# A change to a kernel

A Trainium2 kernel in raw Bass. Each change is traced through the code before it is run; then its result is given, and at the end why.

## The inputs

From the reference program:

~~~python
kernel_name = 'mk_vit_tower_d1_tok_img256_r4_9e0397'
~~~

The reference program's inputs, by name, type and shape:

~~~text
x: float32 [64, 128, 64, 3]
L0_tok_ln0_g: float32 [192]
L0_tok_ln0_b: float32 [192]
L0_tok_ln1_g: float32 [128]
L0_tok_ln1_b: float32 [128]
L0_tok_conv1_w: float32 [128, 128, 5, 3]
L0_tok_conv1_b: float32 [128]
L0_tok_conv2_w: float32 [128, 128, 5, 2]
L0_tok_conv2_b: float32 [128]
L0_tok_conv3_w: float32 [256, 128, 5, 2]
L0_tok_conv3_b: float32 [256]
L0_tok_out_w: float32 [128, 64]
L0_tok_out_b: float32 [64]
L0_attn_wqv_w: float32 [1536, 64]
L0_attn_wqv_b: float32 [1536]
L0_attn_wk: float32 [8, 64]
L0_attn_fanin_w: float32 [64, 64]
L0_attn_fanin_b: float32 [64]
L0_ffn_router_w: float32 [32, 64]
L0_ffn_router_b: float32 [32]
L0_ffn_W1: float32 [32, 64, 16]
L0_ffn_b1: float32 [32, 16]
L0_ffn_W2: float32 [32, 16, 64]
L0_ffn_b2: float32 [32, 64]
~~~

## The kernel

This version passes the check below. Parts that the changes do not touch are left out, as marked.

~~~python
from contextlib import ExitStack
import concourse.bass as bass
from concourse import mybir
F32 = mybir.dt.float32
BF16 = mybir.dt.bfloat16
ALU = mybir.AluOpType
ACT = mybir.ActivationFunctionType
AX = mybir.AxisListType
T = 128
J = 64
LAT = 64
HEADS = 8
HW = HEADS * LAT
E, HID = 32, 16
# ... lines 15 to 18 left out
BLOCK = 16
BLOCKS = LAT // BLOCK
TERMS = 6
ROWS = TERMS * BLOCK
HALF = HW // 2
# ... lines 24 to 27 left out
PLACES = 3
# ... lines 29 to 40 left out
SHARED_LAST = {8: (0, 2, 4, 6), 9: (0, 2), 10: (0, 1), 11: (0, 2), 12: (0, 3, 6), 13: (2, 4, 6), 14: (0, 2, 4), 15: (0, 3)}
D_BEFORE = [sum(not shared(x) for x in range(s)) for s in range(SLOTS + 1)]
A_BEFORE = [sum(shared(x) for x in range(s)) for s in range(SLOTS + 1)]
class Steps:
    def __init__(self, names):
        self.names = names.split()
# ... lines 47 to 57 stand in the diff
NORM_ACT = Steps("x0 x1 turned0 turned")
HAND_ACT = Steps("xT hx")
X_POOL = Steps("rest1 part3")
X_ACT = Steps("part1 part2")
K_ACT = Steps("kT")
K_PE = Steps("kT")
Q_PE = Steps("q")
Q_ACT = Steps("qpart1 qfull qpart2")
Q_POOL = Steps("qrest1 qpart3")
AT_PE = Steps("vf vb turna turnb pv")
AT_ACT = Steps("vf vb exp0 exp1 exp2 exp3 exp4 exp5 exp6 exp7 turneda turnedb half tanh")
AT_POOL = Steps("scalea scaleb")
AT_DVE = Steps("rden sum gate")
EX_PE = Steps("fan turn route turnoh hida hidb out back")
EX_DVE = Steps("h2 stat0 stat1 wait aggr0 aggr1 max rev0 rev1 max2 noh result")
EX_POOL = Steps("var rstd mean shift")
EX_ACT = Steps("x0 x1 turned0 turned noh oh relua relub relu0 relu")
def spread(slot, at, length, count):
    return [n for n in range(count) if at + n * length // count == slot]
KQ0 = dict(kT=18, q=13, q_len=0, qpart1=14, qrest1=14, qpart2=32, qpart3=39)
KQ1 = dict(kT=13, q=8, q_len=6, qpart1=11, qrest1=27, qpart2=41, qpart3=42)
KQ_AT = (KQ0, KQ1)
AT0 = dict(vf=0, vb=5, v_len=0, turn_len=0, exp=27, exp_len=0, rden=30, scale=35, scale_len=9, turna=40, turnb=43,
           pv=46, pv_len=8, half=51, sum=53, tanh=59, gate=60)
AT1 = dict(vf=3, vb=5, v_len=0, turn_len=0, exp=25, exp_len=4, rden=38, scale=33, scale_len=19, turna=43, turnb=45,
           pv=51, pv_len=3, half=52, sum=54, tanh=55, gate=60)
AT_AT = (AT0, AT1)
SECOND = 66
EX_AT = dict(fan=62, h2=62, rstd=61, x=65, turn=67, route=74, pick=76, turnoh=82, hida=87, hidb=89, hid_len=0, out=92,
# ... lines 87 to 94 stand in the diff
LEAD_TAIL = 0
WEIGH = (2, 3)
WARM = 40
def lead_in(first, second, norm, kq, between=None):
    n, k = NORM_AT, KQ_AT[0]
    now = [0, 0]
    def run(job, *slots):
        for x in dict.fromkeys(slots):
# ... lines 103 to 109 left out
    for row, (first_to, second_to) in enumerate(LEAD_IN):
        run_to(row, first_to, second_to)
    run(norm, n["stat"], n["rstd"], n["x"])
    run_to(-1, SLOTS, LEAD_LAST[0])
    run(norm, n["turn"], n["turn"] + 1)
# ... lines 115 to 123 left out
def vit_tower(nc, a, out):
# ... lines 125 to 127 left out
    def last(i):
        return isinstance(i, int) and i == PAIRS - 1
# ... lines 130 to 141 left out
    with ExitStack() as ctx:
        def sb(name, shape, dt=F32):
            return ctx.enter_context(nc.sbuf_tensor(name, shape, dt))
        def sem(name):
            return ctx.enter_context(nc.semaphore(name))
        ident = sb("ident", [T, T])
        ident_b = sb("ident_b", [T, T], BF16)
        ln0g = sb("ln0g", [T, 3 * J])
# ... lines 150 to 164 stand in the diff
        wfan = sb("wfan", [T, LAT])
        wroute = sb("wroute", [T, E])
        we1 = sb("we1", [T, E * HID])
        we2 = sb("we2", [T, 4, 2, LAT])
        be2 = sb("be2", [T, 2, LAT])
        rank = sb("rank", [T, 2, E])
        half = sb("half", [T, 2])
        small = sb("small", [T, 2])
        minus = sb("minus", [T, 2])
        one = sb("one", [T, 1])
        still = sb("still", [T, 2 * T], BF16)
        still_act = sb("still_act", [T, 1])
        xin = sb("xin", [T, 2, 3 * J])
# ... lines 178 to 191 stand in the diff
        x1T_late = sb("x1T_late", [T, 2 * T])
        hx = sb("hx", [T, 2, LAT])
        hx_late = sb("hx_late", [T, 2, LAT])
        xrest = sb("xrest", [T, 2 * LAT])
        xparts = sb("xparts", [T, 2 * BLOCKS, TERMS, BLOCK], BF16)
        kT = sb("kT", [T, 2, BLOCKS, T], BF16)
# ... lines 198 to 207 left out
        S = sb("S", [T, 2, HEADS, T + 1])
        P = sb("P", [T, HEADS, 2, T])
# ... lines 210 to 224 left out
        result = sb("result", [T, 2, LAT])
        psU = ctx.enter_context(nc.psum_tensor("psU", [T, PLACES, BLOCKS, SB, BLOCK], F32))
        psC = ctx.enter_context(nc.psum_tensor("psC", [T, 512], F32))
        psZ = ctx.enter_context(nc.psum_tensor("psZ", [T, 512], F32))
        psZb = psZ[:, :].bitcast(BF16)
        psL = psU[:, PLACES - 1, BLOCKS // 2:BLOCKS].rearrange("p m s w -> p (m s w)")
        loaded_norm = sem("loaded_norm")
        loaded_conv1 = sem("loaded_conv1")
        loaded_keys = sem("loaded_keys")
        loaded_conv2 = sem("loaded_conv2")
        loaded = sem("loaded")
        stilled = sem("stilled")
        ready = sem("ready")
# ... lines 238 to 243 stand in the diff
        made = sem("made")
        d_done = sem("d_done")
        a_abs = sem("a_abs")
        a_paired = sem("a_paired")
        a_half = [sem(f"a_half{n}") for n in range(GROUPS)]
        a_tree = sem("a_tree")
        a_done = sem("a_done")
        lead_pe, lead_act, lead_dve, lead_pool = (sem("lead_" + e) for e in ("pe", "act", "dve", "pool"))
        tok_pe, tok_act, tok_dve, tok_pool = (sem("tok_" + e) for e in ("pe", "act", "dve", "pool"))
        norm_pe, norm_act, norm_dve, norm_pool = (sem("norm_" + e) for e in ("pe", "act", "dve", "pool"))
        hand_act = sem("hand_act")
        parts_act, parts_pool = (sem("parts_" + e) for e in ("act", "pool"))
        keys_pe, keys_act = (sem("keys_" + e) for e in ("pe", "act"))
        pattern_made = sem("pattern_made")
        queries_pe, queries_act, queries_pool = (sem("queries_" + e) for e in ("pe", "act", "pool"))
        at_pe, at_act, at_dve, at_pool = (sem("at_" + e) for e in ("pe", "act", "dve", "pool"))
        ex_pe, ex_act, ex_dve, ex_pool = (sem("ex_" + e) for e in ("pe", "act", "dve", "pool"))
        for_norm = [(ln0g, a["ln0g"]), (ln0b, a["ln0b"])]
        for_conv1 = [(w1, a["w1"]), (b1, a["b1"])]
# ... lines 263 to 276 stand in the diff
            prologue()
            iteration(0, late=False)
            with eng.Fori(1, PAIRS - 2) as i:
                iteration(i)
            iteration(PAIRS - 2, tokens=False)
            iteration(PAIRS - 1, tokens=False, ahead=False)
            epilogue()
        @block.sync
        def _(sp):
            sp.dma_start(xin[:, :, :], x_v[:, 0:2, :]).then_inc(x_in, 16)
            for dst, src in for_norm:
                sp.dma_start(dst[:], src).then_inc(loaded_norm, 16)
            for dst, src in for_conv1:
                sp.dma_start(dst[:], src).then_inc(loaded_conv1, 16)
            for dst, src in for_keys:
                sp.dma_start(dst[:], src).then_inc(loaded_keys, 16)
            def load_x(p):
                if isinstance(p, int) and p == 1:
                    sp.wait_ge(lead_act, TOK_ACT.after(0, "copy"))
                else:
                    sp.wait_ge(tok_act, TOK_ACT.after(p - 2, "copy"))
                sp.dma_start(xin[:, :, :], x_v[:, bass.ds(2 * p, 2), :]).then_inc(x_in, 16)
            def load_flat(b, half):
                c, n = half // 2, half % HALVES
                for part in range(3):
                    sp.dma_start(flat[96 + part:97 + part, n, :, :],
                                 qparts[SB * c:SB * c + SB, b, part, HALF * (half % 2):HALF * (half % 2) + HALF]) \
                        .then_inc(flat_in[n], 16)
            def store(p):
                sp.wait_ge(ex_dve, EX_DVE.after(p, "result"))
                sp.dma_start(out_v[:, bass.ds(2 * p, 2), :], result[:, :, :]).then_inc(stored, 16)
            def prologue():
                load_x(1)
# ... lines 310 to 316 stand in the diff
                load_x(2)
                sp.wait_ge(pattern_made, 15)
                for n in range(HALVES):
                    heads = slice(n % 2 * 4, n % 2 * 4 + 4)
                    sp.dma_start(flat[0:ROWS, n],
                                 pattern[0:ROWS, heads].rearrange("p h m w -> p (h m w)").unsqueeze(1)
                                 .broadcast_to([ROWS, SB, HALF])).then_inc(filled, 16)
                sp.wait_ge(queries_pool, Q_POOL.after(0, "qpart3"))
                for half in range(HALVES):
                    load_flat(0, half)
            def iteration(i, late=True, more=True, ahead=True):
                for j in range(4 * CHUNKS):
                    half = j + HALVES
                    if half < 4 * CHUNKS or ahead:
                        sp.wait_ge(made, SLOTS * i + 4 * (j + 1))
# ... lines 332 to 336 left out
            def epilogue():
                store(PAIRS - 1)
                sp.wait_ge(stored, 16 * PAIRS)
# ... lines 340 to 348 left out
        def _(pe):
# ... lines 350 to 354 left out
            def unit(i, slot):
# ... lines 356 to 358 left out
                if slot == PLACES - 1 and isinstance(i, int) and i == 0:
                    pe.wait_ge(lead_dve, TOK_DVE.after(0, "h"))
# ... lines 361 to 377 left out
                for m in range(BLOCKS):
                    lo = hd % 4 * LAT + m * BLOCK
                    mm = nc.tensor.matmul(psU[:, slot % PLACES, m], kT[0:ROWS + 3, b, m, :],
                                          flat[0:ROWS + 3, half % HALVES, :, lo:lo + BLOCK], start=True, stop=True)
                mm.then_inc(made, 1)
            def tok(p, slot, z=psC, by_pe=tok_pe, by_act=tok_act, by_dve=tok_dve):
                q = max(p - 1, 0) if isinstance(p, int) else p - 1
                for n in spread(slot, TOK_AT["conv1"], TOK_AT["len1"], 15):
                    dy, m = n // 3, n % 3
                    dx, o, w0, wn = ((1, 0, 0, 3), (0, 1, 0, 2), (2, 0, 1, 2))[m]
                    if n == 0:
                        pe.wait_ge(by_dve, TOK_DVE.after(q, "shifta1"))
                    o_v = z[:, 0:6 * J].rearrange("p (b j w) -> p b j w", b=2, w=3)
                    mm = nc.tensor.matmul(o_v[:, :, :, o:o + wn], w1[:, 3 * dy + dx, :],
                                          c1in[:, :, dy:dy + J, w0:w0 + wn], start=(n == 0), stop=(n == 14))
                    if n == 14:
                        mm.then_inc(by_pe, 1)
                for n in spread(slot, TOK_AT["conv2"], TOK_AT["len2"], 10):
                    if n == 0:
                        pe.wait_ge(by_dve, TOK_DVE.after(q, "shiftb1"))
                    dy, dx = n // 2, n % 2
                    mm = nc.tensor.matmul(z[:, 0:4 * J].rearrange("p (b j w) -> p b j w", b=2, w=2),
                                          w2[:, n, :], c2in[:, :, dy:dy + J, dx:dx + 2],
# ... lines 401 to 427 stand in the diff
                    take_bank(norm_act, NORM_ACT.after(p, "turned"))
                    pe.wait_ge(norm_act, NORM_ACT.after(p, "x1"))
                    nc.tensor.transpose(psZ[:, 0:T], x1[:, :, :].rearrange("p b w -> p (b w)"),
                                        ident[:, :]).then_inc(norm_pe, 1)
            def kq(p, b, slot):
                g = 2 * p + b
                if slot == KQ_AT[b]["kT"]:
                    take_bank(keys_act, K_ACT.after(g, "kT"))
                    pe.wait_ge(parts_pool, X_POOL.after(p, "part3"))
                    for m in range(BLOCKS):
                        mm = nc.tensor.transpose(
                            psZb[0:ROWS, m * T:m * T + T],
                            xparts[:, BLOCKS * b + m, :, :].rearrange("p a w -> p (a w)"), ident_b[:, :])
                    mm.then_inc(keys_pe, 1)
                for m in spread(slot, KQ_AT[b]["q"], KQ_AT[b]["q_len"], 2):
                    if m == 0:
                        take_bank(queries_act, Q_ACT.after(g, "qfull"))
                        pe.wait_ge(norm_act, NORM_ACT.after(p, "turned"))
                    mm = nc.tensor.matmul(psZ[:, m * HALF:m * HALF + HALF], x1T[0:65, b * T:b * T + T],
                                          wqv[0:65, m * HALF:m * HALF + HALF], start=True, stop=True)
                    if m == 1:
                        mm.then_inc(queries_pe, 1)
            def attend(p, b, slot, other=None):
                g = 2 * p + b
                for n, name in enumerate(("vf", "vb")):
                    for m in spread(slot, AT_AT[b][name], AT_AT[b]["v_len"], 2):
# ... lines 454 to 457 left out
                        mm = nc.tensor.matmul(psZ[:, m * HALF:m * HALF + HALF], x1T_late[0:65, b * T:b * T + T],
                                              wqv[0:65, lo:lo + HALF], start=True, stop=True)
                        if m == 1:
                            mm.then_inc(at_pe, 1)
                for n, name in enumerate(("turna", "turnb")):
                    z = other if n == 1 and other is not None else psZ
                    for m in spread(slot, AT_AT[b][name], AT_AT[b]["turn_len"], 4):
# ... lines 465 to 470 left out
                        mm = nc.tensor.transpose(z[:, m * T:m * T + T], P[:, 4 * n + m, 0, :], ident[:, :])
                        if m == 3:
                            mm.then_inc(at_pe, 1)
                for n in spread(slot, AT_AT[b]["pv"], AT_AT[b]["pv_len"], HEADS):
# ... lines 475 to 479 left out
                    mm = nc.tensor.matmul(psZ[:, 0:2 * T], v[:, n, :, :].rearrange("p a w -> p (a w)"),
# ... lines 481 to 484 left out
            def experts(p, slot, other=None):
                if slot == EX_AT["fan"]:
                    take_bank(ex_dve, EX_DVE.after(p, "h2"))
                    pe.wait_ge(at_dve, AT_DVE.after(2 * p + 1, "gate"))
                    for b in range(2):
                        mm = nc.tensor.matmul(psZ[:, b * LAT:b * LAT + LAT], gT[0:65, b, :], wfan[0:65, :],
# ... lines 491 to 497 left out
                if slot == EX_AT["route"]:
                    take_bank(ex_dve, EX_DVE.after(p, "noh"))
                    for b in range(2):
                        mm = nc.tensor.matmul(psZ[:, b * E:b * E + E], xa[0:65, b * T:b * T + T], wroute[0:65, :],
                                              start=True, stop=True)
                    mm.then_inc(ex_pe, 1)
                if slot == EX_AT["turnoh"]:
                    take_bank(ex_act, EX_ACT.after(p, "oh"))
                    for b in range(2):
                        mm = nc.tensor.transpose(psZ[0:E, b * T:b * T + T], noh[:, b, :], ident[:, :])
                    mm.then_inc(ex_pe, 1)
                for n, name in enumerate(("hida", "hidb")):
                    z = other if n == 1 and other is not None else psZ
                    for m in spread(slot, EX_AT[name], EX_AT["hid_len"], 2):
# ... lines 512 to 514 left out
                        mm = nc.tensor.matmul(z[:, m * 256:m * 256 + 256], we1[:, q * T:q * T + T], xa[:, :],
                                              start=True, stop=True)
                        if m == 1:
                            mm.then_inc(ex_pe, 1)
                for q in spread(slot, EX_AT["out"], EX_AT["out_len"], 5):
# ... lines 520 to 523 left out
                    mm = nc.tensor.matmul(psZ[:, 0:256], (be2[:, :, :] if q == 4 else we2[:, q, :, :]).rearrange("p a w -> p (a w)"),
                                          ohT[:, :] if q == 4 else hT[:, q, :], start=(q == 0), stop=(q == 4))
                    if q == 4:
                        mm.then_inc(ex_pe, 1)
                if slot == EX_AT["back"]:
                    take_bank(ex_dve, EX_DVE.after(p, "result"))
                    nc.tensor.transpose(psZ[:, 0:2 * LAT], fT[:, :], ident[:, :]).then_inc(ex_pe, 1)
            def prologue():
# ... lines 532 to 534 left out
                def first(s):
                    if s == TOK_AT["conv1"]:
                        pe.wait_ge(loaded_conv1, 16 * len(for_conv1))
                    if s == TOK_AT["conv2"]:
                        pe.wait_ge(loaded_conv2, 16 * len(for_conv2))
                    if s == TOK_AT["conv3"]:
# ... lines 541 to 546 stand in the diff
                if not isinstance(i, int) or i > 0:
                    bank[0] = (at_dve, AT_DVE.after(2 * i - 2, "gate"))
                for s in range(SLOTS):
                    unit(i, s)
                    if late:
                        attend(i - 1, 1, s)
# ... lines 553 to 577 left out
        def _(act):
            def unit(i, slot):
# ... lines 580 to 584 left out
                if u == 0 and not (isinstance(i, int) and i == 0 and c < GROUPS):
# ... lines 586 to 588 left out
            def tok(p, slot, z=psC, by_pe=tok_pe, by_act=tok_act, by_dve=tok_dve, by_pool=tok_pool):
                q = max(p - 1, 0) if isinstance(p, int) else p - 1
                if slot == TOK_AT["copy"]:
                    act.wait_ge(x_in, 16 * (p + 1))
                    if not (isinstance(p, int) and p < 2):
                        act.wait_ge(tok_dve, TOK_DVE.after(p - 2, "h"))
                    nc.scalar.activation(z[:, 0:6 * J], xin[:, :, :].rearrange("p b f -> p (b f)"),
                                         ACT.Copy).then_inc(by_act, 1)
                if slot == TOK_AT["conv1"] + TOK_AT["len1"]:
                    act.wait_ge(by_pe, TOK_PE.after(q, "conv1"))
                    nc.scalar.activation(z[:, 0:6 * J], z[:, 0:6 * J], ACT.Relu,
                                         bias=b1[:, 0:1]).then_inc(by_act, 1)
                if slot == TOK_AT["conv2"] + TOK_AT["len2"]:
                    act.wait_ge(by_pe, TOK_PE.after(q, "conv2"))
                    nc.scalar.activation(z[:, 0:4 * J], z[:, 0:4 * J], ACT.Relu,
# ... lines 604 to 626 stand in the diff
                    if not (isinstance(p, int) and p == 0):
                        act.wait_ge(parts_pool, X_POOL.after(p - 1, "rest1"))
                    for b in range(2):
                        nc.scalar.activation(x1[:, b, :], h[:, b, :], ACT.Identity, bias=nmr["n"][:, b:b + 1],
                                             scale=rstd["n"][:, b:b + 1]).then_inc(norm_act, 1)
                xs = x1[:, :, :].rearrange("p b (m w) -> p (b m) w", w=BLOCK).unsqueeze(2)
                rs = xrest[:, :].rearrange("p (m w) -> p m w", w=BLOCK).unsqueeze(2)
                if slot == NORM_AT["part1"]:
                    act.wait_ge(norm_act, NORM_ACT.after(p, "x1"))
                    if not (isinstance(p, int) and p == 0):
# ... lines 637 to 643 left out
                if slot == NORM_AT["turn"] + 1:
                    act.wait_ge(norm_pe, NORM_PE.after(p, "turn"))
                    if not (isinstance(p, int) and p == 0):
# ... lines 647 to 650 left out
            def hand(p, slot):
                if slot == HAND_AT["xT"]:
                    if not (isinstance(p, int) and p == 0):
                        act.wait_ge(at_pe, AT_PE.after(2 * p - 1, "vb"))
                    act.wait_ge(norm_act, NORM_ACT.after(p, "turned"))
                    nc.scalar.activation(x1T_late[0:LAT, :], x1T[0:LAT, :], ACT.Copy).then_inc(hand_act, 1)
# ... lines 657 to 709 left out
            def experts(p, slot, other=None):
                if slot == EX_AT["x"]:
                    act.wait_ge(ex_pool, EX_POOL.after(p, "shift"))
                    for b in range(2):
                        nc.scalar.activation(x2[:, b, :], h2[:, b, :], ACT.Identity, bias=nmr["e"][:, b:b + 1],
                                             scale=rstd["e"][:, b:b + 1]).then_inc(ex_act, 1)
# ... lines 716 to 720 left out
                if slot == EX_AT["turnoh"] + 1:
                    act.wait_ge(ex_pe, EX_PE.after(p, "turnoh"))
                    nc.scalar.activation(xa[96:128, :], psZ[0:E, 0:2 * T], ACT.Copy).then_inc(ex_act, 1)
                    nc.scalar.activation(ohT[0:E, :], psZ[0:E, 0:2 * T], ACT.Identity, bias=one[0:E, 0:1],
                                         scale=-1.0).then_inc(ex_act, 1)
# ... lines 726 to 767 left out
        def _(dve):
# ... lines 769 to 778 left out
            def last_adds(i, slot):
# ... lines 780 to 784 left out
                nc.vector.tensor_reduce(S[:, b, heads[0]:heads[-1] + 1:heads[1] - heads[0], SB * c:SB * c + SB],
                                        absd[:, c % GROUPS, 0, 0:len(heads), 0:SB * BLOCK]
                                        .rearrange("p u (s w) -> p u s w", w=BLOCK)[:, :, :, 0:WIDTH[slot // HEADS]],
                                        AX.X, ALU.add).then_inc(a_done, 1)
# ... lines 789 to 792 left out
            def stats(x, name, sm, after):
                for b in range(2):
                    nc.vector.bn_stats(st[name][:, b, :], x[:, b, :]).then_inc(sm, 1)
                dve.wait_ge(sm, after("stat1"))
                dve.sem_inc(sm, 1)
                for b in range(2):
                    nc.vector.bn_aggr(mv[name][:, b, :], st[name][:, b, :]).then_inc(sm, 1)
            def affine(name, g, bb, dst, n, q, z, by_dve, by_pool, lead=None):
                dve.wait_ge(by_dve, TOK_DVE.after(q, f"aggr{name}1"))
                for b in range(2):
                    y = z[:, b * n:b * n + n]
                    nc.vector.scalar_tensor_tensor(y, y, mv[name][:, b, 0:1], g[:, :],
                                                   ALU.subtract, ALU.mult).then_inc(by_dve, 1)
                if lead:
                    lead("conv%d" % ("abc".index(name) + 1))
# ... lines 808 to 813 stand in the diff
            def tok(p, slot, z=psC, by_pe=tok_pe, by_act=tok_act, by_dve=tok_dve, by_pool=tok_pool):
                q = max(p - 1, 0) if isinstance(p, int) else p - 1
                def lead(step):
                    if isinstance(p, int) and p == 1:
                        dve.wait_ge(lead_pe, TOK_PE.after(0, step))
                def after(name):
                    return lambda s: TOK_DVE.after(q, s[:-1] + name + s[-1])
                def rows(n):
                    return z[:, 0:2 * n].rearrange("p (b f) -> p b f", b=2)
                if slot == TOK_AT["a"]:
                    dve.wait_ge(by_act, TOK_ACT.after(q, "copy"))
                    stats(rows(3 * J), "a", by_dve, after("a"))
                if slot == TOK_AT["a"] + TOK_AT["gap"]:
                    affine("a", ln0g, ln0b, c1in, 3 * J, q, z, by_dve, by_pool, lead)
                if slot == TOK_AT["b"]:
                    dve.wait_ge(by_act, TOK_ACT.after(q, "relu1"))
                    stats(rows(3 * J), "b", by_dve, after("b"))
                if slot == TOK_AT["b"] + TOK_AT["gap"]:
                    affine("b", ln0g, ln0b, c2in, 3 * J, q, z, by_dve, by_pool, lead)
                if slot == TOK_AT["c"]:
                    dve.wait_ge(by_act, TOK_ACT.after(q, "relu2"))
                    stats(rows(2 * J), "c", by_dve, after("c"))
# ... lines 836 to 849 stand in the diff
                        dve.wait_ge(lead_dve, TOK_DVE.after(0, "h"))
                    else:
                        dve.wait_ge(tok_dve, TOK_DVE.after(p - 1, "h"))
                    stats(h, "n", norm_dve, lambda s: NORM_DVE.after(p, s))
            def attend(p, b, slot):
                g = 2 * p + b
# ... lines 856 to 858 left out
                if slot == AT_AT[b]["sum"]:
                    dve.wait_ge(at_act, AT_ACT.after(g, "half"))
                    nc.vector.tensor_tensor(psZ[0:LAT, 0:T], psZ[0:LAT, 0:T], o_half[0:LAT, :], ALU.add) \
                        .then_inc(at_dve, 1)
                if slot == AT_AT[b]["gate"]:
                    dve.wait_ge(at_act, AT_ACT.after(g, "tanh"))
                    nc.vector.scalar_tensor_tensor(gT[0:LAT, b, :], th[0:LAT, :], 1.0, psZ[0:LAT, 0:T],
                                                   ALU.add, ALU.mult).then_inc(at_dve, 1)
            def experts(p, slot):
# ... lines 868 to 872 left out
                if slot == EX_AT["h2"]:
                    dve.wait_ge(ex_pe, EX_PE.after(p, "fan"))
                    dve.wait_ge(hand_act, HAND_ACT.after(p, "hx"))
                    nc.vector.scalar_tensor_tensor(h2[:, :, :], zl, 0.5, hx_late[:, :, :],
                                                   ALU.mult, ALU.add).then_inc(ex_dve, 1)
                    dve.wait_ge(ex_dve, done("h2"))
                    stats(h2, "e", ex_dve, done)
                if slot == EX_AT["pick"]:
                    dve.wait_ge(ex_pe, EX_PE.after(p, "route"))
                    nc.vector.tensor_reduce(top[:, :], zr, AX.X, ALU.max).then_inc(ex_dve, 1)
                    dve.wait_ge(ex_dve, done("max"))
                    for b in range(2):
                        nc.vector.scalar_tensor_tensor(zv[:, b, :], zr[:, b, :], top[:, b:b + 1], rank[:, b, :],
                                                       ALU.is_ge, ALU.mult).then_inc(ex_dve, 1)
                    dve.wait_ge(ex_dve, done("rev1"))
                    nc.vector.tensor_reduce(top2[:, :], zv, AX.X, ALU.max).then_inc(ex_dve, 1)
# ... lines 889 to 891 left out
                if slot == EX_AT["back"] + 1:
# ... lines 893 to 895 left out
                    nc.vector.tensor_tensor(result[:, :, :], zl, h2[:, :, :], ALU.add).then_inc(ex_dve, 1)
            def prologue():
# ... lines 898 to 900 left out
                def split_keys():
                    dve.wait_ge(loaded_keys, 16 * len(for_keys))
                    nc.vector.tensor_copy(ident_b[:, :], ident[:, :]).then_inc(pattern_made, 1)
                    nc.vector.tensor_reduce(pick[0:ROWS, 0:1], ident[0:ROWS, 0:2 * BLOCK], AX.X, ALU.add).then_inc(pattern_made, 1)
                    nc.vector.tensor_reduce(pick[0:ROWS, 1:2], ident[0:ROWS, 5 * BLOCK:6 * BLOCK], AX.X, ALU.add).then_inc(pattern_made, 1)
                    nc.vector.tensor_reduce(pick[0:ROWS, 2:3], ident[0:ROWS, 2 * BLOCK:4 * BLOCK], AX.X, ALU.add).then_inc(pattern_made, 1)
                    nc.vector.tensor_reduce(pick[0:ROWS, 3:4], ident[0:ROWS, 4 * BLOCK:5 * BLOCK], AX.X, ALU.add).then_inc(pattern_made, 1)
                    nc.vector.tensor_reduce(diag[0:ROWS, :], ident[0:ROWS, 0:ROWS].rearrange("p (a w) -> p w a", w=BLOCK),
                                            AX.X, ALU.add).then_inc(pattern_made, 1)
# ... lines 910 to 912 left out
                    nc.vector.tensor_tensor(wrest[:, :], wk_v, wparts[:, 0, :], ALU.subtract).then_inc(pattern_made, 1)
                def weigh():
# ... lines 915 to 917 left out
                    nc.vector.tensor_tensor(wparts[:, 2, :], wrest[:, :], wparts[:, 1, :], ALU.subtract).then_inc(pattern_made, 1)
                    nc.vector.tensor_tensor(pick[0:ROWS, 0:1], pick[0:ROWS, 0:1], pick[0:ROWS, 1:2], ALU.add).then_inc(pattern_made, 1)
                    dve.wait_ge(pattern_made, 11)
                    nc.vector.tensor_scalar(wpick[0:ROWS, :], wparts[0:ROWS, 0, :], pick[0:ROWS, 0:1], None,
                                            ALU.mult).then_inc(pattern_made, 1)
                    for n in range(1, 3):
                        dve.wait_ge(pattern_made, 11 + n)
                        nc.vector.scalar_tensor_tensor(wpick[0:ROWS, :], wparts[0:ROWS, n, :], pick[0:ROWS, 1 + n:2 + n],
                                                       wpick[0:ROWS, :], ALU.mult, ALU.add).then_inc(pattern_made, 1)
                    dve.wait_ge(pattern_made, 14)
                    nc.vector.tensor_tensor(
                        pattern[0:ROWS].rearrange("p h m w -> p (h m) w"),
# ... lines 930 to 935 stand in the diff
                        dve.wait_ge(ready, READY)
# ... lines 937 to 945 stand in the diff
                        nc.vector.memset(be2[64:128, :, :], 0.0).then_inc(ones, 1)
                        for t in (x1T, x1T_late):
# ... lines 948 to 953 stand in the diff
                    if row == WEIGH[0]:
                        split_keys()
                    if row == WEIGH[1]:
                        weigh()
                lead_in(first, lambda s: tok(1, s), lambda s: norm(0, s), lambda s: None, between)
# ... lines 959 to 980 left out
        def _(pool):
# ... lines 982 to 990 left out
            def tree(i, slot):
# ... lines 992 to 998 left out
                nc.gpsimd.tensor_tensor(lo, lo, hi, ALU.add).then_inc(a_tree, 1)
                rows = lo.rearrange("p u (s w) -> p u s w", w=BLOCK)
                for k in range(1, LEVELS[c]):
                    width = BLOCK >> k
                    pool.wait_ge(a_tree, before + k)
                    lo, hi = rows[:, :, :, 0:width], rows[:, :, :, width:2 * width]
                    nc.gpsimd.tensor_tensor(lo, lo, hi, ALU.add).then_inc(a_tree, 1)
# ... lines 1006 to 1010 left out
            def root(name, dve_sem, value, pool_sem, done):
                pool.wait_ge(dve_sem, value)
                nc.gpsimd.tensor_tensor(ve[name][:, :], mv[name][:, :, 1], small[:, :], ALU.add).then_inc(pool_sem, 1)
                pool.wait_ge(pool_sem, done("var"))
                nc.gpsimd.tensor_tensor(rstd[name][:, :], ve[name][:, :], half[:, :], ALU.pow).then_inc(pool_sem, 1)
            def shift(name, pool_sem, done):
                pool.wait_ge(pool_sem, done("rstd"))
                nc.gpsimd.tensor_tensor(mr[name][:, :], mv[name][:, :, 0], rstd[name][:, :], ALU.mult).then_inc(pool_sem, 1)
                pool.wait_ge(pool_sem, done("mean"))
                nc.gpsimd.tensor_tensor(nmr[name][:, :], mr[name][:, :], minus[:, :], ALU.mult).then_inc(pool_sem, 1)
            def tok(p, slot, by_dve=tok_dve, by_pool=tok_pool):
                q = max(p - 1, 0) if isinstance(p, int) else p - 1
# ... lines 1023 to 1036 stand in the diff
                if slot == NORM_AT["rstd"]:
                    root("n", norm_dve, NORM_DVE.after(p, "aggr1"), norm_pool, done)
                    shift("n", norm_pool, done)
                if slot == NORM_AT["rest1"]:
                    pool.wait_ge(parts_act, X_ACT.after(p, "part1"))
                    nc.gpsimd.tensor_tensor(xrest[:, :].rearrange("p (m w) -> p m w", w=BLOCK),
                                            x1[:, :, :].rearrange("p b (m w) -> p (b m) w", w=BLOCK),
                                            xparts[:, :, 0, :], ALU.subtract).then_inc(parts_pool, 1)
                if slot == NORM_AT["part3"]:
                    pool.wait_ge(parts_act, X_ACT.after(p, "part2"))
                    nc.gpsimd.tensor_tensor(xparts[:, :, 5, :], xrest[:, :].rearrange("p (m w) -> p m w", w=BLOCK),
                                            xparts[:, :, 1, :], ALU.subtract).then_inc(parts_pool, 1)
                if slot == NORM_AT["hx"]:
                    pool.wait_ge(norm_act, NORM_ACT.after(p, "x1"))
                    if not (isinstance(p, int) and p == 0):
                        pool.wait_ge(hand_act, HAND_ACT.after(p - 1, "hx"))
                    nc.gpsimd.tensor_tensor(hx[:, :, :], h[:, :, :], x1[:, :, :], ALU.add).then_inc(norm_pool, 1)
            def kq(p, b, slot):
                g = 2 * p + b
                if slot == KQ_AT[b]["qrest1"]:
                    pool.wait_ge(queries_act, Q_ACT.after(g, "qfull"))
                    nc.gpsimd.tensor_tensor(qrest[:, :], qrest[:, :], qparts[:, b, 0, :], ALU.subtract).then_inc(queries_pool, 1)
                if slot == KQ_AT[b]["qpart3"]:
                    pool.wait_ge(queries_act, Q_ACT.after(g, "qpart2"))
                    nc.gpsimd.tensor_tensor(qparts[:, b, 2, :], qrest[:, :], qparts[:, b, 1, :],
                                            ALU.subtract).then_inc(queries_pool, 1)
# ... lines 1063 to 1104 left out
def lay_out(x, L0_tok_ln0_g, L0_tok_ln0_b, L0_tok_ln1_g, L0_tok_ln1_b, L0_tok_conv1_w, L0_tok_conv1_b,
# ... lines 1106 to 1109 left out
    def rows(v, *shape):
        return np.broadcast_to(np.reshape(v, (1,) + shape), (T,) + shape)
# ... lines 1112 to 1152 left out
~~~

## The check

Each version is built for the chip and then run in the instruction-level simulator with its race detector on. The run must end, and the outputs must be finite and agree with the reference within bounds. A version can fail by a data race, a semaphore race, a deadlock, NaN or inf, wrong values, a read of memory that it has not written, or a refusal by the build. The simulator fills memory that was never written with NaN and refuses most reads of bytes that still belong to an earlier tile.

## Change 1, to the kernel above

~~~diff
--- before.py
+++ after.py
@@ -47,11 +47,11 @@
     def after(self, n, name):
         return n * len(self.names) + (self.names.index(name) + 1)
 TOK_PE = Steps("conv1 conv2 conv3 turn out")
-TOK_ACT = Steps("copy relu1 relu2 relu3a relu3b norm0 norm1 turned")
+TOK_ACT = Steps("copy relu1 relu2 relu3")
 LN = "stat{0}0 stat{0}1 wait{0} aggr{0}0 aggr{0}1 "
 LN_APPLY = "gain{0}0 gain{0}1 shift{0}0 shift{0}1 "
-TOK_DVE = Steps("".join(LN.format(x) + LN_APPLY.format(x) for x in "abc") + LN.format("d") + "h")
-TOK_POOL = Steps("vara rstda varb rstdb varc rstdc vard rstdd meand shiftd")
+TOK_DVE = Steps("".join(LN.format(x) + LN_APPLY.format(x) for x in "abc") + LN.format("d") + "h0 h")
+TOK_POOL = Steps("vara rstda varb rstdb varc rstdc vard rstdd")
 NORM_DVE = Steps("stat0 stat1 wait aggr0 aggr1")
 NORM_POOL = Steps("var rstd mean shift hx")
 NORM_PE = Steps("turn")
@@ -87,8 +87,8 @@
              out_len=4, back=100)
 NORM_AT = dict(stat=1, rstd=2, x=9, turn=24, part1=20, rest1=19, part2=50, part3=50, hx=82)
 HAND_AT = dict(xT=12, hx=83)
-TOK_AT = dict(copy=3, a=7, conv1=14, len1=22, b=47, conv2=56, len2=10, c=67, conv3=76, len3=33, d=112, turn=121,
-              out=126, root=0, gap=4)
+TOK_AT = dict(copy=3, a=7, conv1=14, len1=22, b=47, conv2=56, len2=10, c=67, conv3=76, len3=30, d=113, turn=110,
+              out=118, root=0, gap=4)
 LEAD_IN = [(36, 18), (41, 21), (52, 22), (56, 24), (59, 24), (66, 29), (71, 37), (77, 37), (79, 39), (81, 41),
            (81, 56), (117, 68), (118, 75), (128, 78)]
 LEAD_LAST = (92, 111, 124)
@@ -150,15 +150,21 @@
         ln0b = sb("ln0b", [T, 3 * J])
         ln1g = sb("ln1g", [T, 2 * J])
         ln1b = sb("ln1b", [T, 2 * J])
-        ln1g_col = sb("ln1g_col", [T, 1])
-        ln1b_col = sb("ln1b_col", [T, 1])
+        ln1g_col = sb("ln1g_col", [T, 2])
+        ln1b_col = sb("ln1b_col", [T, 2])
         w1 = sb("w1", [T, 15, T])
         w2 = sb("w2", [T, 10, T])
         w3 = sb("w3", [T, 10, 2 * T])
         b1 = sb("b1", [T, 1])
         b2 = sb("b2", [T, 1])
-        b3 = sb("b3", [T, 2])
-        wout = sb("wout", [T, LAT])
+        b3 = sb("b3", [1, 2 * T])
+        ones_row = sb("ones_row", [1, T])
+        wout = sb("wout", [T, 2, LAT])
+        wgain = sb("wgain", [T, 2, LAT])
+        wshift = sb("wshift", [T, 2, LAT])
+        average = sb("average", [T, T])
+        wcentre = sb("wcentre", [T, 2, 2 * LAT])
+        cout = sb("cout", [T, LAT])
         bout = sb("bout", [T, 2, LAT])
         wqv = sb("wqv", [T, 3 * HW])
         wk = sb("wk", [T, HEADS, LAT])
@@ -178,14 +184,15 @@
         c1in = sb("c1in", [T, 2, J + 4, 3])
         c2in = sb("c2in", [T, 2, J + 4, 3])
         c3in = sb("c3in", [T, 2, J + 4, 2])
-        resn = sb("resn", [T, 2, 2 * J])
-        resT = sb("resT", [T, 2, T])
+        parity = sb("parity", [T, 2])
+        wdiff = sb("wdiff", [T, 2, LAT])
+        res = sb("res", [T, 2, T])
         st = {k: sb("st" + k, [T, 2, 6]) for k in "abcdne"}
         mv = {k: sb("mv" + k, [T, 2, 2]) for k in "abcdne"}
         ve = {k: sb("ve" + k, [T, 2]) for k in "abcdne"}
         rstd = {k: sb("rstd" + k, [T, 2]) for k in "abcdne"}
-        mr = {k: sb("mr" + k, [T, 2]) for k in "dne"}
-        nmr = {k: sb("nmr" + k, [T, 2]) for k in "dne"}
+        mr = {k: sb("mr" + k, [T, 2]) for k in "ne"}
+        nmr = {k: sb("nmr" + k, [T, 2]) for k in "ne"}
         h = sb("h", [T, 2, LAT])
         x1 = sb("x1", [T, 2, LAT])
         x1T = sb("x1T", [T, 2 * T])
@@ -238,6 +245,8 @@
         ones = sem("ones")
         filled = sem("filled")
         zeroed = sem("zeroed")
+        folded = sem("folded")
+        averaged = sem("averaged")
         x_in = sem("x_in")
         stored = sem("stored")
         flat_in = [sem(f"flat_in{n}") for n in range(HALVES)]
@@ -263,14 +272,19 @@
         for_keys = [(ident, a["ident"]), (wk, a["wk"])]
         for_conv2 = [(w2, a["w2"]), (b2, a["b2"]), (ln1g, a["ln1g"]), (ln1b, a["ln1b"])]
         weights = [
-            (w3[:], a["w3"]), (b3[:], a["b3"]), (ln1g_col[:], a["ln1g_col"]), (ln1b_col[:], a["ln1b_col"]), (wout[:], a["wout"]),
-            (bout[:], a["bout"]), (rank[:], a["rank"]), (we2[:, :, 0, :], a["we2"]), (we2[:, :, 1, :], a["we2"]),
+            (w3[:], a["w3"]), (b3[0:1, 0:T], a["b3"][:, 0:1].rearrange("t o -> o t")),
+            (b3[0:1, T:2 * T], a["b3"][:, 1:2].rearrange("t o -> o t")), (bout[:], a["bout"]), (rank[:], a["rank"]), (we2[:, :, 0, :], a["we2"]), (we2[:, :, 1, :], a["we2"]),
         ]
+        for b in range(2):
+            for hf in range(2):
+                here, there = slice(b, T, 2), slice(hf * J, hf * J + J)
+                weights += [(ln1g_col[here, hf:hf + 1], a["ln1g_col"][there, :]),
+                            (ln1b_col[here, hf:hf + 1], a["ln1b_col"][there, :]), (wout[here, hf, :], a["wout"][there, :])]
         parts_of = [
             (wqv[0:65, :], a["wqv"]), (wfan[0:65, :], a["wfan"]), (wroute[0:65, :], a["wroute"]),
             (we1[0:65, :], a["we1"]), (we1[96:128, :], a["shut"]), (be2[0:E, 0, :], a["be2"]), (be2[0:E, 1, :], a["be2"]),
         ]
-        READY, ONES = 9, 8
+        READY, ONES = 9, 10
         LOADED = 16 * (len(weights) + len(parts_of))
         block = ctx.enter_context(nc.Block())
         def program(eng, prologue, iteration, epilogue):
@@ -310,7 +324,7 @@
                 for dst, src in for_conv2:
                     sp.dma_start(dst[:], src).then_inc(loaded_conv2, 16)
                 for dst, src in weights:
-                    sp.dma_start(dst, src).then_inc(loaded, 16)
+                    sp.dma_start(dst, src, allow_slow_non_contiguous=dst.shape[0] == 1).then_inc(loaded, 16)
                 sp.wait_ge(zeroed, 1)
                 for dst, src in parts_of:
                     sp.dma_start(dst, src).then_inc(loaded, 16)
@@ -401,27 +415,24 @@
                                           start=(n == 0), stop=(n == 9))
                     if n == 9:
                         mm.then_inc(by_pe, 1)
-                for n in spread(slot, TOK_AT["conv3"], TOK_AT["len3"], 20):
+                for n in spread(slot, TOK_AT["conv3"], TOK_AT["len3"], 11):
                     if n == 0:
                         pe.wait_ge(by_act, TOK_ACT.after(q, "relu2"))
                         pe.wait_ge(by_dve, TOK_DVE.after(q, "shiftc1"))
-                    hf, m = n // 10, n % 10
-                    dy, dx = m // 2, m % 2
-                    mm = nc.tensor.matmul(z[:, 0:2 * T].rearrange("p (b a j) -> p b a j", b=2, a=2)[:, :, hf, :],
-                                          w3[:, m, hf * T:hf * T + T], c3in[:, :, dy:dy + J, dx],
-                                          start=(m == 0), stop=(m == 9))
-                    if n == 19:
-                        mm.then_inc(by_pe, 1)
+                    if n < 10:
+                        mm = nc.tensor.matmul(z[:, 0:2 * T], c3in[:, n % 2, n // 2:n // 2 + J, :].rearrange("p j b -> p (j b)"), w3[:, n, :],
+                                              start=(n == 0), stop=False)
+                    else:
+                        nc.tensor.matmul(z[:, 0:2 * T], ones_row[:, :], b3[:, :], start=False, stop=True).then_inc(by_pe, 1)
                 if slot == TOK_AT["turn"]:
-                    pe.wait_ge(by_act, TOK_ACT.after(q, "norm1"))
-                    for b in range(2):
-                        mm = nc.tensor.transpose(z[:, b * T:b * T + T], resn[:, b, :], ident[:, :])
+                    pe.wait_ge(by_act, TOK_ACT.after(q, "relu3"))
+                    for hf in range(2):
+                        mm = nc.tensor.transpose(z[:, hf * T:hf * T + T], res[:, hf, :], ident[:, :])
                     mm.then_inc(by_pe, 1)
                 if slot == TOK_AT["out"]:
-                    pe.wait_ge(by_act, TOK_ACT.after(q, "turned"))
-                    for b in range(2):
-                        mm = nc.tensor.matmul(z[:, b * LAT:b * LAT + LAT], resT[:, b, :], wout[:, :],
-                                              start=True, stop=True)
+                    for hf in range(2):
+                        mm = nc.tensor.matmul(z[:, 2 * T:2 * T + 2 * LAT], res[:, hf, :], wcentre[:, hf, :],
+                                              start=(hf == 0), stop=(hf == 1))
                     mm.then_inc(by_pe, 1)
             def norm(p, slot):
                 if slot == NORM_AT["turn"]:
@@ -541,6 +552,15 @@
                         pe.wait_ge(loaded, LOADED)
                         pe.wait_ge(pattern_made, 1)
                         pe.wait_ge(ones, ONES)
+                    if s == TOK_AT["turn"]:
+                        pe.wait_ge(folded, 4)
+                        for n, w in enumerate((wgain, wshift)):
+                            for hf in range(2):
+                                mm = nc.tensor.matmul(psZ[:, n * LAT:n * LAT + LAT], average[:, :], w[:, hf, :],
+                                                      start=(hf == 0), stop=(hf == 1))
+                        mm.then_inc(averaged, 1)
+                    if s == TOK_AT["out"]:
+                        pe.wait_ge(folded, 11)
                     tok(0, s, psL, lead_pe, lead_act, lead_dve)
                 lead_in(first, lambda s: tok(1, s), lambda s: norm(0, s), lambda s: kq(0, 0, s))
             def iteration(i, late=True, tokens=True, ahead=True):
@@ -604,23 +624,10 @@
                                          bias=b2[:, 0:1]).then_inc(by_act, 1)
                 if slot == TOK_AT["conv3"] + TOK_AT["len3"]:
                     act.wait_ge(by_pe, TOK_PE.after(q, "conv3"))
-                    for hf in range(2):
-                        y = z[:, 0:2 * T].rearrange("p (b a j) -> p b a j", b=2, a=2)[:, :, hf, :]
-                        nc.scalar.activation(y, y, ACT.Relu, bias=b3[:, hf:hf + 1]).then_inc(by_act, 1)
-                if slot == TOK_AT["d"] + TOK_AT["gap"]:
-                    act.wait_ge(by_pool, TOK_POOL.after(q, "shiftd"))
-                    if isinstance(p, int) and p == 1:
-                        act.wait_ge(lead_pe, TOK_PE.after(0, "turn"))
-                    for b in range(2):
-                        nc.scalar.activation(resn[:, b, :], z[:, b * 2 * J:(b + 1) * 2 * J], ACT.Identity,
-                                             bias=nmr["d"][:, b:b + 1], scale=rstd["d"][:, b:b + 1]).then_inc(by_act, 1)
-                if slot == TOK_AT["turn"] + 1:
-                    act.wait_ge(by_pe, TOK_PE.after(q, "turn"))
                     if isinstance(p, int) and p == 1:
                         act.wait_ge(lead_pe, TOK_PE.after(0, "out"))
-                    nc.scalar.activation(resT[:, :, :], z[:, 0:2 * T].rearrange("p (b t) -> p b t", b=2),
-                                         ACT.Identity, bias=ln1b_col[:, 0:1], scale=ln1g_col[:, 0:1])\
-                        .then_inc(by_act, 1)
+                    nc.scalar.activation(res[:, :, :].rearrange("p a t -> p (a t)"), z[:, 0:2 * T],
+                                         ACT.Relu).then_inc(by_act, 1)
             def norm(p, slot):
                 if slot == NORM_AT["x"]:
                     act.wait_ge(norm_pool, NORM_POOL.after(p, "shift"))
@@ -808,6 +815,13 @@
                 dve.wait_ge(by_pool, TOK_POOL.after(q, "rstd" + name))
                 for b in range(2):
                     dve.wait_ge(by_dve, TOK_DVE.after(q, f"gain{name}{b}"))
+                    if name == "c":
+                        to = c3in[:, :, 2:2 + J, b].rearrange("p w j -> p j w")
+                        y = z[:, b * n:b * n + n].rearrange("p (j w) -> p j w", w=2)
+                        nc.vector.scalar_tensor_tensor(to, y, rstd[name][:, b:b + 1],
+                                                       bb[:, :].rearrange("p (j w) -> p j w", w=2),
+                                                       ALU.mult, ALU.add).then_inc(by_dve, 1)
+                        continue
                     nc.vector.scalar_tensor_tensor(dst[:, b, 2:2 + J, :].rearrange("p j w -> p (j w)"),
                                                    z[:, b * n:b * n + n], rstd[name][:, b:b + 1], bb[:, :],
                                                    ALU.mult, ALU.add).then_inc(by_dve, 1)
@@ -836,14 +850,16 @@
                 if slot == TOK_AT["c"] + TOK_AT["gap"]:
                     affine("c", ln1g, ln1b, c3in, 2 * J, q, z, by_dve, by_pool, lead)
                 if slot == TOK_AT["d"]:
-                    dve.wait_ge(by_act, TOK_ACT.after(q, "relu3b"))
-                    stats(rows(2 * J), "d", by_dve, after("d"))
+                    dve.wait_ge(by_pe, TOK_PE.after(q, "turn"))
+                    stats(z[:, 0:2 * T].rearrange("p (f b) -> p b f", b=2), "d", by_dve, after("d"))
                 if slot == TOK_AT["out"] + 1:
                     dve.wait_ge(by_pe, TOK_PE.after(q, "out"))
                     if not (isinstance(p, int) and p == 0):
                         dve.wait_ge(norm_pool, NORM_POOL.after(p - 1, "hx"))
-                    nc.vector.tensor_tensor(h[:, :, :], z[:, 0:2 * LAT].rearrange("p (b w) -> p b w", b=2),
-                                            bout[:, :, :], ALU.add).then_inc(by_dve, 1)
+                    dve.wait_ge(by_pool, TOK_POOL.after(q, "rstdd"))
+                    for b in range(2):
+                        nc.vector.scalar_tensor_tensor(h[:, b, :], z[:, 2 * T + b * LAT:2 * T + b * LAT + LAT],
+                                                       rstd["d"][:, b:b + 1], cout[:, :], ALU.mult, ALU.add).then_inc(by_dve, 1)
             def norm(p, slot):
                 if slot == NORM_AT["stat"]:
                     if isinstance(p, int) and p == 0:
@@ -930,6 +946,25 @@
                         wpick[0:ROWS, :].rearrange("p (m w) -> p m w", w=BLOCK),
                         diag[0:ROWS, :].unsqueeze(1).broadcast_to([ROWS, HEADS * BLOCKS, BLOCK]),
                         ALU.mult).then_inc(pattern_made, 1)
+                def weigh_out():
+                    dve.wait_ge(loaded, LOADED)
+                    for hf in range(2):
+                        nc.vector.tensor_scalar(wgain[:, hf, :], wout[:, hf, :], ln1g_col[:, hf:hf + 1], None,
+                                                ALU.mult).then_inc(folded, 1)
+                        nc.vector.tensor_scalar(wshift[:, hf, :], wout[:, hf, :], ln1b_col[:, hf:hf + 1], float(T),
+                                                ALU.mult, ALU.mult).then_inc(folded, 1)
+                def fold():
+                    dve.wait_ge(averaged, 1)
+                    dve.wait_ge(ones, ONES)
+                    for hf in range(2):
+                        nc.vector.tensor_tensor(wdiff[:, hf, :], wgain[:, hf, :], psZ[:, 0:LAT], ALU.subtract).then_inc(folded, 1)
+                    for b in range(2):
+                        nc.vector.tensor_reduce(parity[:, b:b + 1], ident[:, b:T:2], AX.X, ALU.add).then_inc(folded, 1)
+                    dve.wait_ge(folded, 8)
+                    for b in range(2):
+                        nc.vector.tensor_scalar(wcentre[:, :, b * LAT:b * LAT + LAT], wdiff[:, :, :], parity[:, b:b + 1], None,
+                                                ALU.mult).then_inc(folded, 1)
+                    nc.vector.tensor_tensor(cout[:, :], psZ[:, LAT:2 * LAT], bout[:, 0, :], ALU.add).then_inc(folded, 1)
                 def first(s):
                     if s == TOK_AT["a"] + TOK_AT["gap"]:
                         dve.wait_ge(loaded_norm, 16 * len(for_norm))
@@ -937,9 +972,11 @@
                     if s == TOK_AT["c"] + TOK_AT["gap"]:
                         dve.wait_ge(loaded_conv2, 16 * len(for_conv2))
                         dve.wait_ge(ones, ONES)
-                    if s == TOK_AT["out"]:
-                        dve.wait_ge(loaded, LOADED)
+                    if s == TOK_AT["d"]:
+                        fold()
                     tok(0, s, psL, lead_pe, lead_act, lead_dve, lead_pool)
+                    if s == TOK_AT["c"] + TOK_AT["gap"]:
+                        weigh_out()
                     if s == TOK_AT["a"] + TOK_AT["gap"]:
                         nc.vector.memset(we1[64:96, :], 0.0).then_inc(zeroed, 1)
                         nc.vector.memset(be2[32:64, :, :], 0.0).then_inc(ones, 1)
@@ -948,6 +985,8 @@
                             nc.vector.memset(t[64:65, :], 1.0).then_inc(ones, 1)
                         nc.vector.memset(gT[64:65, :, :], 2.0).then_inc(ones, 1)
                         nc.vector.memset(xa[64:65, :], 1.0).then_inc(ones, 1)
+                        nc.vector.memset(ones_row[:, :], 1.0).then_inc(ones, 1)
+                        nc.vector.memset(average[:, :], 0.5 / T).then_inc(ones, 1)
                         nc.vector.memset(S[:, :, :, T:T + 1], 0.0).then_inc(ones, 1)
                         nc.vector.memset(kT[ROWS:ROWS + 3], -1.0).then_inc(ones, 1)
                 def between(row):
@@ -1023,14 +1062,9 @@
                 for name in "abcd":
                     if slot == TOK_AT[name] + TOK_AT["root"]:
                         if isinstance(p, int) and p == 1:
-                            if name == "d":
-                                pool.wait_ge(lead_act, TOK_ACT.after(0, "norm1"))
-                            else:
-                                pool.wait_ge(lead_dve, TOK_DVE.after(0, f"shift{name}1"))
+                            pool.wait_ge(lead_dve, TOK_DVE.after(0, "h" if name == "d" else f"shift{name}1"))
                         root(name, by_dve, TOK_DVE.after(q, f"aggr{name}1"), by_pool,
                              lambda s: TOK_POOL.after(q, s + name))
-                        if name == "d":
-                            shift("d", by_pool, lambda s: TOK_POOL.after(q, s + "d"))
             def norm(p, slot):
                 def done(s):
                     return NORM_POOL.after(p, s)
~~~

### Trace

1. The diff, hunk by hunk.
- Steps: TOK_ACT has 4 names, TOK_DVE ends "h0 h", and TOK_POOL loses meand and shiftd.
- TOK_AT: len3=30, d=113, turn=110, out=118.
- Buffers: two-column ln1g_col/ln1b_col; b3 as one row; ones_row, wgain, wshift, average, wcentre, cout, parity, wdiff, res; resn and resT go, and so do mr/nmr "d".
- Semaphores folded and averaged; ONES=10.
- DMA: b3 as rows, and gains and wout onto every second partition.
- PE: conv3 with operands swapped, turn of res, out into columns 256:384, averaging into psZ.
- ACT: one relu3.
- DVE: affine "c" layout, stats d after turn, h in two instructions, weigh_out, fold, two memsets.
- Pool: one wait for root d.

2. Conv3 algebra. The stationary `c3in[:, n % 2, n // 2:n // 2 + J, :]` has 64·2=128 columns (j,b), and the moving `w3[:, n, :]` has 256. n=0 is dy 0, dx 0; n=5 is dy 2, dx 1; n=9 is dy 4, dx 1. The old code used dy=m//2, dx=m%2, so the taps match. n=10 is a K=1 product of ones_row [1,128] and b3 [1,256], adding the bias of each output column. start is set only at n=0, stop at n=10, and all outputs cover 0:256, so one accumulation group stands. The output is [(j,b), (hf,t)].

3. Does c3in hold that layout? `c3in[:, :, 2:2 + J, b].rearrange("p w j -> p j w")` writes (w,j,b), and the source z is (j,w) per b. Shapes are both [128,64,2]. The margins remain axis-2 entries 0,1 and 66,67, the same bytes as before, whatever zeroing in the omitted lines covers them.

4. LayerNorm fold. Partition q=2j+b of wout, half hf, holds feature hf·64+j, from `here, there`. average = 0.5/128. The sum over 128 partitions and two halves counts each feature twice, so the product is sum/128, the mean of wgain. For wshift the factor 128 turns it into the plain sum. wdiff = wgain − mean gives the centred product; parity keeps rows with q%2==b. h = out·rstd + cout, and cout = shift sum + bout. Values match. Stats: transpose gives z[t, hf·128+2j+b], and "(f b) -> p b f" gives f=hf·64+j, 128 items. Right.

5. folded counts. weigh_out gives 4; fold gives wdiff 6, parity 8, wcentre 10, cout 11. `pe.wait_ge(folded, 4)` precedes averaging; `averaged` rises on the last of four matmuls. fold waits for it, which also covers wgain, since PE had seen 4. `dve.wait_ge(folded, 8)` covers wdiff and parity before wcentre. PE waits for 11 before out, so `dve.wait_ge(by_pe, ...out)` brings cout along to h. Only DVE increments folded, so no other increment can meet the wait.

6. First writers. wout and gains: `dve.wait_ge(loaded, LOADED)` in weigh_out. LOADED uses len(weights), which grows with the list. ident in fold: split_keys, in row 2, waited loaded_keys, and slot 113 comes in row 11. ones: be2 two, x1T two, gT, xa, ones_row, average, S, kT make 10. PE waits for 10 before conv3, and averaging comes later.

7. Could the new LOADED wait at DVE slot 71 hang? SP's parts_of wait for `zeroed`, which DVE raised at slot 11, earlier on its queue. SP's load_x(1) needs only the lead copy. PE already waited for LOADED at slot 76. No cycle in the printed lines.

8. Slot order: relu3 at 76+30=106, turn 110, averaging before it, fold and d at 113, Pool root at 113, out 118, h at 119. Each wait points to an earlier slot, or at 113 from Pool to DVE. The lead-in takes slots in the same rows on each engine as far as printed. Removed waits on shiftd and turned lose their increments too; TOK indices come from Steps, so no stale number remains.

9. Reuse of buffers. res for p=1: `act.wait_ge(lead_pe, TOK_PE.after(0, "out"))`. For later p, relu3 waits for conv3 of p, issued on PE after the previous out, and matmuls complete in order. Pool root d for p=1 waits lead "h", after DVE read rstd d. rstd d for later p waits for aggr d, behind h on DVE's queue. The next copy into z waits for `"h"`, now the second of the two h instructions.

10. psZ. Averaging writes psZ[:,0:128] in two finished groups; the second start clears bits, not data. fold reads psZ, and its last read increments folded to 11, which PE awaits at 118. The next printed psZ user, norm's turn, comes later on PE. Omitted warm-up lines are not judged.

11. Bank of z. out writes columns 256:384 of the bank whose columns 0:256 DVE reads in stats d. Is out held behind those reads? In the loop, unit(118) needs the place of slot 115; the deciding wait is among the omitted lines. In the lead-in, PE waits at out for folded 11, which DVE reaches before `stats(...)`, so no printed wait orders out after bn_stats. The Trainium skill's PSUM page says a TensorE write and a VectorE read of one bank and quadrant collide only when simultaneous, different columns included. Bytes are disjoint. In row 11 the first token's PE reaches 110, then the second token's ten conv2 matmuls (slots 56 to 65) follow before out in a later row, against two 128-element reads. Overlap in time is unlikely there; for the second token, norm and key work seems to intervene. This stays open rather than closed.

12. Operand legality. Each VectorE instruction has at most one PSUM input: wdiff, cout, h, affine "c". Pool touches none. Matmul outputs are 256, 128 or 64 columns within 512. The DMA's stride-2 partitions lie in dim 0. The transposed b3 source has 128 single elements and carries the non-contiguous flag. Growth in bytes per partition is a few KiB, and the total cannot be formed.

13. Weighing. Algebra, counts, first writers and slot order all close. The riskiest new access is out's write into the bank that stats d reads: bytes are separated by `z[:, 2T:2T + 2 * LAT]`, but the lead-in holds the order only by spacing. If that were counted as a conflict, a data race would be the failure. The forecast is a pass, with that reserve.

Verdict before the run: it passes the check (chance of passing: 60 in 100).

### Result

The version failed with a data race.

~~~text
PsumBankConflict: PSUM bank conflict (core 0): PE WRITE(psU) and the earlier DVE READ(psU) both use PSUM bank 5, partitions 0-31, and nothing orders them: the earlier instruction is DVE instruction #85 and engine PE is only synchronized with DVE instructions through #83.
Prior Instruction I-6131 : DVE BNStats out=[dt.float32@std_set+6:[[12, 128], [1, 6]]] in=[dt.float32@psU_set+2561:[[3072, 128], [2, 128]]]  update:S[lead_dve]++1
Current Instruction I-974 :  PE Matmult wait:S[folded]>=11 out=[dt.float32@psU_set+2816:[[3072, 128], [1, 128]]] in=[dt.float32@wcentre_set:[[256, 128], [1, 128]], dt.float32@res_set:[[256, 128], [1, 128]]] start_tensor_calc=True stop_tensor_calc=False tile_size=(128, 128) tile_position=(0, 0) 
~~~

## Trying a fix

Step 11 left this open. PE's `out` matmul I-974, held only by `folded` 11 (DVE #83), writes psU bank 5 while BNStats #85 may read it. PE must wait for `statd1`; placed inside `tok`, the wait also orders psC for later tokens.

~~~diff
--- before.py
+++ after.py
@@ -431,4 +431,5 @@
                     mm.then_inc(by_pe, 1)
                 if slot == TOK_AT["out"]:
+                    pe.wait_ge(by_dve, TOK_DVE.after(q, "statd1"))
                     for hf in range(2):
                         mm = nc.tensor.matmul(z[:, 2 * T:2 * T + 2 * LAT], res[:, hf, :], wcentre[:, hf, :],
~~~

Both bn_stats reads are counted by `statd1`, so the write into columns 256:384 follows them. The later `waitd` increment comes after DVE's own wait for that count, so it cannot race with it. DVE needs only `turn`, issued earlier on PE, so no cycle shows. A fault in the left-out lines, or a conflict on psZ that this one hid, remains the main risk. Chance of passing: 86 in 100.

The patched version passed the check.

The run confirms that the order for which `statd1` stands is enough for this check; the patched version was not run on a chip. The patch cures the fault and gives up any overlap of out with the `bn_stats`. Two uses of "only" in the try are false: `pe.wait_ge(by_act, TOK_ACT.after(q, "relu3"))` also stands before out, and `fold()`, ahead of the statistics, has `dve.wait_ge(averaged, 1)`. PE issues that averaging before turn, so no cycle follows.

## Why change 1 failed

The rule comes from the check's message: a PE write and an earlier DVE read of one PSUM bank and partitions must be ordered, and disjoint columns do not excuse it.

The passing kernel had `pe.wait_ge(by_act, TOK_ACT.after(q, "norm1"))` before the transposes and `pe.wait_ge(by_act, TOK_ACT.after(q, "turned"))` before the out matmuls. Both ran back through shiftd and rstdd to aggr d, hence to both reads.

A run on a chip could be harmed: the Trainium skill's PSUM page says simultaneous access to one bank and quadrant raises `PSUM_COLLISION` and corrupts colliding reads. PE may already be waiting when 11 arrives, releasing it just as the `bn_stats` start.

The trace in hindsight. Step 11 found the pair and the missing order, then discounted it: "Overlap in time is unlikely there". It assumed that ten conv2 matmuls of the second token would outlast the reads. The check asks for an order, not spacing. The spacing argument is weak too: those matmuls can run while DVE is still in `fold()`.

Step 8 traced the removed waits only for stale numbers. PE learned that the statistics were finished from its wait for "norm1" at turn, which became a wait for "relu3", and again from the deleted wait for "turned"; no step said so. Step 13 made the missing order a mere reserve and leaned on separate bytes, although step 11 had just cited that different columns still collide.

For the loop on psC, step 11's idea that a unit's place wait helps rests on unprinted lines. The failing run stopped in psL, so it did not settle that case. In the patched version the wait inside `tok` orders psC as well, whatever those lines hold.

To carry over. When a change drops an engine hop that stood between a VectorE or ScalarE access and a later matmul into the same PSUM bank and quadrant, find the semaphore that now carries that access's completion to PE; other columns or intervening matmuls are no substitute.
